# GNN kernel: LayerNorm prologue re-split over three engines, early Sqrt table use, accumulator clearing moved to VectorE, and final-stage staging merged onto ScalarE

A Trainium2 kernel in raw Bass, reviewed for correctness before it was run.

## The reference

~~~python
import numpy as np
import jax
import jax.numpy as jnp
def _softmax(x, axis=-1):
    return jax.nn.softmax(x, axis=axis)
def _gelu(x):
    return jax.nn.gelu(x, approximate=True)
def _silu(x):
    return jax.nn.silu(x)
def _sigmoid(x):
    return jax.nn.sigmoid(x)
def _layernorm(x, axis=-1, eps=1e-05):
    m = jnp.mean(x, axis=axis, keepdims=True)
    v = jnp.var(x, axis=axis, keepdims=True)
    return (x - m) / jnp.sqrt(v + eps)
def _scatter_add(tgt, idx, src, axis=0):
    return tgt.at[idx].add(src)
def _segment_sum(src, seg, n):
    return jax.ops.segment_sum(src, seg, n)
kernel_name = 'mk_gnn_preln_d1_gnn_r8_b88e6f'
def setup_inputs(seed: int=0):
    np.random.seed(seed)
    _w = jnp.asarray
    def _rec_inputs():
        import jax
        import jax.numpy as jnp
        _gk = jax.random.key(seed)
        x = -0.0005121 + 1.001 * jax.random.normal(jax.random.fold_in(_gk, 1), (12500, 64), jnp.float32)
        _s = jax.random.randint(jax.random.fold_in(_gk, 2), (100000,), 0, 12500, jnp.int32)
        _d = jax.random.randint(jax.random.fold_in(_gk, 3), (100000,), 0, 12500, jnp.int32)
        _loop = jnp.arange(12500, dtype=jnp.int32)
        src = jnp.concatenate([_s, _d, _loop])
        dst = jnp.concatenate([_d, _s, _loop])
        _o = jnp.argsort(dst, stable=True)
        src = src[_o]
        dst = dst[_o]
        edge_attr_64 = -9.77346e-05 + 0.999888 * jax.random.normal(jax.random.fold_in(_gk, 12), (212500, 64), jnp.float32)
        return (x, src, dst, edge_attr_64)
    x, src, dst, edge_attr_64 = _rec_inputs()
    def _L0_gnn_setup():
        import jax, jax.numpy as jnp
        import numpy as np
        N_NODES = 6250
        N_EDGES = 100000
        NODE_DIM = 64
        EDGE_DIM = 64
        OUT_DIM = 64
        key = jax.random.key(seed)
        ks = jax.random.split(key, 8)
        y = jax.random.normal(ks[0], (N_NODES, NODE_DIM), jnp.float32)
        edge_x = jax.random.normal(ks[1], (N_EDGES, EDGE_DIM), jnp.float32)
        src = jax.random.randint(ks[2], (N_EDGES,), 0, N_NODES, jnp.int32)
        dst = jax.random.randint(ks[3], (N_EDGES,), 0, N_NODES, jnp.int32)
        d_in = NODE_DIM + EDGE_DIM
        s = 1.0 / np.sqrt(d_in).astype(np.float32)
        W_pre = jax.random.uniform(ks[4], (d_in, d_in), jnp.float32, -s, s)
        b_pre = jax.random.uniform(ks[5], (d_in,), jnp.float32, -s, s)
        W_up = jax.random.uniform(ks[6], (d_in, OUT_DIM), jnp.float32, -s, s)
        b_up = jax.random.uniform(ks[7], (OUT_DIM,), jnp.float32, -s, s)
        return {'y': y, 'edge_x': edge_x, 'src': src, 'dst': dst, 'W_pre': W_pre, 'b_pre': b_pre, 'W_up': W_up, 'b_up': b_up}
    _L0_gnn_all = _L0_gnn_setup()
    _L0_gnn_in = {k: v for k, v in _L0_gnn_all.items() if k in ('W_pre', 'b_pre', 'W_up', 'b_up')}
    del _L0_gnn_all
    return {'x': x, 'src': src, 'dst': dst, 'edge_attr_64': edge_attr_64, 'L0_gnn_W_pre': _L0_gnn_in['W_pre'], 'L0_gnn_b_pre': _L0_gnn_in['b_pre'], 'L0_gnn_W_up': _L0_gnn_in['W_up'], 'L0_gnn_b_up': _L0_gnn_in['b_up']}
def reference(x, src, dst, edge_attr_64, L0_gnn_W_pre, L0_gnn_b_pre, L0_gnn_W_up, L0_gnn_b_up):
    import jax
    import jax.numpy as jnp
    def _L0_gnn_ref(y, edge_x, src, dst, W_pre, b_pre, W_up, b_up):
        import jax, jax.numpy as jnp
        import numpy as np
        N_NODES = 6250
        N_EDGES = 100000
        NODE_DIM = 64
        EDGE_DIM = 64
        OUT_DIM = 64
        msg_in = jnp.concatenate([y[src], edge_x], axis=1)
        msg = jax.nn.relu(msg_in @ W_pre + b_pre)
        num = y.shape[0]
        z_sum = jax.ops.segment_sum(msg, dst, num_segments=num)
        deg = jax.ops.segment_sum(jnp.ones(dst.shape, msg.dtype), dst, num_segments=num)
        z = z_sum / jnp.maximum(deg, 1.0)[:, None]
        h = jax.nn.relu(z @ W_up + b_up) + y
        return jnp.where(deg[:, None] > 0, h, y)
    h = jnp.maximum(_layernorm(x, axis=-1), 0.0)
    x = x + _L0_gnn_ref(h, edge_attr_64, src, dst, L0_gnn_W_pre, L0_gnn_b_pre, L0_gnn_W_up, L0_gnn_b_up)
    return x
_drawn_inputs = setup_inputs
def setup_inputs(seed=0):
    import zlib
    import numpy as np
    out = dict(_drawn_inputs(seed))
    spreads = {}
    factors = {'edge_attr_64': 3.412, 'L0_gnn_b_pre': 7.034}
    for name, (base, spread) in spreads.items():
        noise = np.random.default_rng([zlib.crc32(name.encode()), seed]).standard_normal(out[name].shape)
        drawn = base * np.exp(spread * noise) if base else spread * noise
        out[name] = jnp.asarray(drawn.astype(out[name].dtype))
    for name, factor in factors.items():
        out[name] = (out[name] * factor).astype(out[name].dtype)
    return out
~~~

## The kernel before

This version passed the check below.

~~~python
import concourse.bass as bass
from concourse import mybir
from contextlib import ExitStack
def gnn_kernel(nc, x, src, dst, edge, W_pre, b_pre, W_up, b_up, out):
    f32, bf16, i32 = mybir.dt.float32, mybir.dt.bfloat16, mybir.dt.int32
    ALU, ACT, AX = mybir.AluOpType, mybir.ActivationFunctionType, mybir.AxisListType
    N, D = x.shape
    E, DE = edge.shape
    F = D + DE
    P = 128
    EPS = 1e-5
    J = 4
    CHUNK = J * P
    CHUNKS = E // CHUNK
    U = 5
    STEPS = CHUNKS // U
    TAIL0 = CHUNKS * CHUNK
    TAIL = E - TAIL0
    WIN = 64
    assert STEPS * U == CHUNKS and STEPS <= P and 0 < TAIL <= P and F == P
    NP = 125
    NK = N // NP
    PIECES = 4
    KA = 17
    KP = NK // PIECES
    assert NP * NK == N and PIECES * KP == NK
    GE = 125
    GT = E // GE
    GN = 500
    GB = -(-N // GN)
    assert GE * GT == E
    ACCW = max(GB * GN, N + WIN)
    FK = 5
    FSTEPS = NK // FK
    C = D + 1
    assert FSTEPS * FK == NK
    src_steps = src[0:TAIL0].rearrange("(i e) -> i e", i=STEPS)
    dst_steps = dst[0:TAIL0].rearrange("(i e) -> i e", i=STEPS)
    edge_chunks = edge[0:TAIL0, :].rearrange("(c p j) f -> c p j f", p=P, j=J)
    x_nodes = x.rearrange("(p k) f -> p k f", k=NK)
    out_nodes = out.rearrange("(p k) f -> p k f", k=NK)
    h_table = nc.dram_tensor("h_table", [N, D], f32)
    h_table_nodes = h_table.rearrange("(p k) f -> p k f", k=NK)
    with ExitStack() as ctx:
        def sb(name, shape, dt=f32):
            return ctx.enter_context(nc.sbuf_tensor(name, shape, dt))
        def sem(name):
            return ctx.enter_context(nc.semaphore(name))
        ident = sb("ident", [P, P])
        ones = sb("ones", [P, 1])
        iota = sb("iota", [P, GN])
        eps = sb("eps", [P, 1])
        w_pre = sb("w_pre", [P, F])
        w_up = sb("w_up", [P, C])
        b_neg = sb("b_neg", [P, F])
        b_col = sb("b_col", [F, 1])
        b_wide = sb("b_wide", [F, P])
        b_up_all = sb("b_up_all", [P, D])
        b_last = sb("b_last", [P, C])
        x_sb = sb("x_sb", [NP, NK, D])
        stats = sb("stats", [NP, NK, 6])
        m_sum = sb("m_sum", [NP, NK])
        m_dif = sb("m_dif", [NP, NK])
        var = sb("var", [NP, NK])
        rstd = sb("rstd", [NP, NK])
        shift = sb("shift", [NP, NK])
        late = sb("late", [P, NK * D])
        h_nodes = late[0:NP, :].rearrange("p (k f) -> p k f", k=NK)
        base_f = sb("base_f", [STEPS, U])
        acc = sb("acc", [P, 2, ACCW])
        IDX = U * CHUNK
        src_f, dst_f = acc[0:STEPS, 0, 0:IDX], acc[0:STEPS, 0, IDX:2 * IDX]
        src_cols = sb("src_cols", [P, STEPS + 1, U, J], i32)
        rel_cols = sb("rel_cols", [P, STEPS, U, J])
        base_row = sb("base_row", [1, CHUNKS + 1], i32)
        base_ok = sb("base_ok", [1, CHUNKS + 1], i32)
        ext = sb("ext", [STEPS, 2])
        outside = sb("outside", [STEPS, 2])
        n_outside_f = sb("n_outside_f", [1, 1])
        n_outside = sb("n_outside", [1, 1], i32)
        comb = [sb(f"comb{u}", [P, J, F]) for u in range(U)]
        src_idx = [sb(f"src_idx{u}", [P, J], i32) for u in range(U)]
        onehot = [sb(f"onehot{u}", [P, J, WIN]) for u in range(U)]
        SLOT = [0, 1, 0, 1, 2]
        assert len(SLOT) == U
        comb_t = [sb(f"comb_t{b}", [F, J, P]) for b in range(3)]
        msg = [sb(f"msg{b}", [P, J, F]) for b in range(3)]
        deg_win = sb("deg_win", [P, WIN])
        tail_comb = sb("tail_comb", [TAIL, F])
        tail_src = sb("tail_src", [TAIL, 1], i32)
        tail_dst = sb("tail_dst", [TAIL, 2], i32)
        tail_dst_f = sb("tail_dst_f", [TAIL, 2])
        tail_rel = sb("tail_rel", [TAIL, 1])
        tail_out = sb("tail_out", [TAIL, 2])
        tail_onehot = sb("tail_onehot", [TAIL, WIN])
        g_dst = sb("g_dst", [GE, 1], i32)
        g_src = sb("g_src", [GE, 1], i32)
        g_dst_f = sb("g_dst_f", [GE, 1])
        g_onehot = comb[1][0:GE, :, :].rearrange("p j f -> p (j f)")[:, 0:GN]
        FS = 4
        assert FSTEPS % FS == 0
        sums, upd, res = [], [], []
        at = 0
        for s in range(FS):
            sums.append(late[:, at:at + 2 * FK * NP].rearrange("q (c k p) -> q c k p", c=2, k=FK))
            at += 2 * FK * NP
        for buffers in (upd, res):
            for s in range(2):
                buffers.append(late[0:NP, at:at + FK * D].rearrange("p (k f) -> p k f", k=FK))
                at += FK * D
        assert at <= NK * D
        deg_max = [sb(f"deg_max{s}", [NP, FK]) for s in range(2)]
        deg_inv = [sb(f"deg_inv{s}", [NP, FK]) for s in range(2)]
        bank = [ctx.enter_context(nc.psum_tensor(f"bank{i}", [P, 512], f32)) for i in range(8)]
        ps_t = bank[0:3]
        ps_m = bank[3:6]
        ps_w = [bank[6], bank[7], bank[6], bank[7], bank[6]]
        ps_cnt, ps_bias = bank[6], bank[3]
        ps_g = bank[6]
        ps_f = bank[0:4]
        src_banks, dst_banks = bank[0:4], bank[4:8]
        x_in = [sem(f"x_in{g}") for g in range(PIECES)]
        src_in, dst_in, base_in, tail_in, weights_in = (
            sem("src_in"), sem("dst_in"), sem("base_in"), sem("tail_in"), sem("weights_in"))
        consts_made, pool_prep, v_prep = sem("consts_made"), sem("pool_prep"), sem("v_prep")
        src_float, dst_float, dst_rel = sem("src_float"), sem("dst_float"), sem("dst_rel")
        src_turned, rel_turned = sem("src_turned"), sem("rel_turned")
        src_cols_done, rel_cols_done = sem("src_cols_done"), sem("rel_cols_done")
        var_done, std_done, scale_done = sem("var_done"), sem("std_done"), sem("scale_done")
        h_by_act, h_by_dve, h_stored = sem("h_by_act"), sem("h_by_dve"), sem("h_stored")
        acc_zero = sem("acc_zero")
        b_wide_made, bias_multiplied, bias_made = sem("b_wide_made"), sem("bias_multiplied"), sem("bias_made")
        out_cols, counted, flag_ready = sem("out_cols"), sem("counted"), sem("flag_ready")
        edge_in = [sem(f"edge_in{u}") for u in range(U)]
        h_in = [sem(f"h_in{u}") for u in range(U)]
        src_idx_set, gathers_begun = sem("src_idx_set"), sem("gathers_begun")
        turned, evacuated, multiplied = sem("turned"), sem("evacuated"), sem("multiplied")
        msg_ready, onehot_ready, summed, added = sem("msg_ready"), sem("onehot_ready"), sem("summed"), sem("added")
        deg_summed, deg_added = sem("deg_summed"), sem("deg_added")
        tail_h_in, xh_done = sem("tail_h_in"), sem("xh_done")
        g_in, g_h_in, g_turned, g_evac, g_mult = sem("g_in"), sem("g_h_in"), sem("g_turned"), sem("g_evac"), sem("g_mult")
        g_msg, g_hot, g_summed, g_added, g_dst_ready, g_next = (
            sem("g_msg"), sem("g_hot"), sem("g_summed"), sem("g_added"), sem("g_dst_ready"), sem("g_next"))
        acc_final = sem("acc_final")
        z_staged, deg_staged, projected, f_max, f_inv, upd_ready, res_ready = (
            sem("z_staged"), sem("deg_staged"), sem("projected"), sem("f_max"), sem("f_inv"), sem("upd_ready"),
            sem("res_ready"))
        stored = [sem("stored0"), sem("stored1")]
        DONE = CHUNKS + 1
        FLAG_MAX = 2 * STEPS + 2 * TAIL
        def node_piece(g):
            return slice(g * KP, (g + 1) * KP)
        block = ctx.enter_context(nc.Block())
        @block.sync
        def _(sp):
            for g in range(PIECES):
                sp.dma_start(x_sb[:, node_piece(g), :], x_nodes[:, node_piece(g), :]).then_inc(x_in[g], 16)
            def load_edges(i, u):
                sp.dma_start(comb[u][:, :, D:F],
                             edge_chunks[bass.ds(i * U + u, 1), :, :, :].rearrange("c p j f -> (c p) j f")
                             ).then_inc(edge_in[u], 16)
            for g in range(PIECES):
                sp.wait_ge(h_by_act, g + 1)
                sp.wait_ge(h_by_dve, g + 1)
                sp.dma_start(h_table_nodes[:, node_piece(g), :], h_nodes[:, node_piece(g), :]).then_inc(h_stored, 16)
            for u in range(U):
                load_edges(0, u)
            with sp.Fori(1, STEPS) as i:
                for u in range(U):
                    sp.wait_ge(turned, i * U + (u - U + 1))
                    load_edges(i, u)
            sp.wait_ge(flag_ready, 1)
            flag = sp.value_load(n_outside[0:1, 0:1], min_val=0, max_val=FLAG_MAX)
            with sp.If(flag > 0):
                with sp.Fori(0, GT) as t:
                    sp.wait_ge(g_next, t + 1)
                    sp.dma_start(g_dst[:, :], dst[bass.ds(t * GE, GE)].rearrange("(p a) -> p a", a=1)).then_inc(g_in, 16)
                    sp.dma_start(g_src[:, :], src[bass.ds(t * GE, GE)].rearrange("(p a) -> p a", a=1)).then_inc(g_in, 16)
                    sp.dma_start(comb[0][0:GE, 0, D:F], edge[bass.ds(t * GE, GE), :]).then_inc(g_in, 16)
            with sp.Else():
                sp.nop()
            with sp.Fori(0, FSTEPS // 2) as i:
                for s in range(2):
                    sp.wait_ge(res_ready, 2 * i + (s + 1))
                    sp.dma_start(out_nodes[:, bass.ds((2 * i + s) * FK, FK), :], res[s]).then_inc(stored[s], 16)
            for s in range(2):
                sp.wait_ge(stored[s], 16 * (FSTEPS // 2))
        @block.gpsimd
        def _(pool):
            steps = [0]
            def step(ins):
                steps[0] += 1
                ins.then_inc(pool_prep, 1)
                pool.wait_ge(pool_prep, steps[0])
            step(pool.memset(ident[:, :], 0.0))
            pool.affine_select(out=ident[:, :], in_=ident[:, :], compare_op=ALU.not_equal, fill=1.0,
                               base=0, pattern=[[-1, P]], channel_multiplier=1).then_inc(consts_made, 1)
            pool.iota(iota[:, :], pattern=[[1, GN]], base=0, channel_multiplier=0,
                      allow_small_or_imprecise_dtypes=True).then_inc(consts_made, 1)
            pool.memset(acc[:, 1, :], 0.0).then_inc(acc_zero, 1)
            pool.wait_ge(dst_float, 1)
            step(pool.tensor_copy(base_f[:, :], dst_f.rearrange("i (u e) -> i u e", u=U)[:, :, 0]))
            for u in range(U):
                part = dst_f[:, u * CHUNK:(u + 1) * CHUNK]
                pool.tensor_scalar(part, part, base_f[:, u:u + 1], None, ALU.subtract).then_inc(dst_rel, 1)
            pool.memset(acc[:, 0, 2 * IDX:ACCW], 0.0).then_inc(acc_zero, 1)
            def gather(u):
                pool.sem_inc(gathers_begun, 1)
                for j in range(J):
                    pool.indirect_dma_start(
                        out=comb[u][:, j, 0:D], out_offset=None, in_=h_table[:, :],
                        in_offset=bass.IndirectOffsetOnAxis(ap=src_idx[u][:, j:j + 1], axis=0),
                        bounds_check=N - 1).then_inc(h_in[u], 16)
            pool.wait_ge(h_stored, 16 * PIECES)
            for u in range(U):
                pool.wait_ge(src_idx_set, u + 1)
                gather(u)
            with pool.Fori(1, STEPS) as i:
                for u in range(U):
                    pool.wait_ge(src_idx_set, i * U + (u + 1))
                    pool.wait_ge(turned, i * U + (u - U + 1))
                    gather(u)
            pool.wait_ge(tail_in, 16 * 4)
            pool.indirect_dma_start(
                out=tail_comb[:, 0:D], out_offset=None, in_=h_table[:, :],
                in_offset=bass.IndirectOffsetOnAxis(ap=tail_src[:, 0:1], axis=0),
                bounds_check=N - 1).then_inc(tail_h_in, 16)
            pool.wait_ge(flag_ready, 1)
            flag = pool.value_load(n_outside[0:1, 0:1], min_val=0, max_val=FLAG_MAX)
            with pool.If(flag > 0):
                with pool.Fori(0, GT) as t:
                    pool.wait_ge(g_in, 48 * t + 48)
                    pool.sem_inc(gathers_begun, 1)
                    pool.indirect_dma_start(
                        out=comb[0][0:GE, 0, 0:D], out_offset=None, in_=h_table[:, :],
                        in_offset=bass.IndirectOffsetOnAxis(ap=g_src[:, 0:1], axis=0),
                        bounds_check=N - 1).then_inc(g_h_in, 16)
            with pool.Else():
                pool.nop()
            deg_by_node = acc[:, 1, 0:N].rearrange("q (p k) -> q k p", k=NK)
            def stage(m, s, first):
                if not first:
                    pool.wait_ge(projected, m - (FS - 1))
                pool.tensor_copy(sums[s][:, 1, :, :], deg_by_node[:, bass.ds(m * FK, FK), :]).then_inc(deg_staged, 1)
            def finish(m, s, first):
                pool.wait_ge(upd_ready, m + 1)
                if not first:
                    pool.wait_ge(stored[s % 2], 8 * (m - s % 2))
                pool.tensor_tensor(res[s % 2], upd[s % 2], x_sb[:, bass.ds(m * FK, FK), :], ALU.add
                                   ).then_inc(res_ready, 1)
            pool.wait_ge(acc_final, 1)
            for s in range(FS):
                stage(s, s, True)
                if s >= 2:
                    finish(s - 2, s - 2, True)
            with pool.Fori(1, FSTEPS // FS) as i:
                for s in range(FS):
                    stage(i * FS + s, s, False)
                    finish(i * FS + (s - 2), s, False)
            for s in range(2):
                finish(FSTEPS - 2 + s, s, False)
        @block.scalar
        def _(act):
            act.dma_start(src_f.bitcast(i32), src_steps).then_inc(src_in, 16)
            act.dma_start(dst_f.bitcast(i32), dst_steps).then_inc(dst_in, 16)
            act.dma_start(w_pre[:, :], W_pre).then_inc(weights_in, 16)
            act.dma_start(w_up[:, 0:D], W_up).then_inc(weights_in, 16)
            act.dma_start(b_up_all[:, :], b_up.rearrange("(a f) -> a f", a=1).broadcast_to([P, D])).then_inc(weights_in, 16)
            act.dma_start(b_neg[:, :], b_pre.rearrange("(a f) -> a f", a=1).broadcast_to([P, F])).then_inc(weights_in, 16)
            act.dma_start(b_col[:, :], b_pre.rearrange("(f a) -> f a", a=1)).then_inc(weights_in, 16)
            act.wait_ge(src_in, 16)
            act.activation(src_f, src_f.bitcast(i32), ACT.Copy).then_inc(src_float, 1)
            act.wait_ge(dst_in, 16)
            act.activation(dst_f, dst_f.bitcast(i32), ACT.Copy).then_inc(dst_float, 1)
            for g in range(PIECES + 1):
                if g < PIECES:
                    ks = node_piece(g)
                    act.wait_ge(var_done, g + 1)
                    act.activation(rstd[:, ks], var[:, ks], ACT.Sqrt, scale=1.0 / D, bias=eps[0:NP, 0:1]
                                   ).then_inc(std_done, 1)
                if g > 0:
                    act.wait_ge(scale_done, g)
                    for k in range((g - 1) * KP, (g - 1) * KP + KA):
                        last = act.activation(h_nodes[:, k, :], x_sb[:, k, :], ACT.Relu,
                                              scale=rstd[:, k:k + 1], bias=shift[:, k:k + 1])
                    last.then_inc(h_by_act, 1)
            per_bank = U * J // 4
            src_flat = src_cols[:, 0:STEPS, :, :].rearrange("p i u j -> p i (u j)")
            for q in range(4):
                act.wait_ge(src_turned, q + 1)
                act.activation(src_flat[:, :, q * per_bank:(q + 1) * per_bank],
                               src_banks[q][:, 0:per_bank * STEPS].rearrange("p (m i) -> p i m", m=per_bank),
                               ACT.Copy).then_inc(src_cols_done, 1)
            act.wait_ge(src_cols_done, 4 + 1)
            for u in range(U):
                act.activation(src_idx[u][:, :], src_cols[:, 0, u, :], ACT.Copy).then_inc(src_idx_set, 1)
            with nc.allow_non_contiguous_dma(reason="one index of each chunk"):
                act.dma_start(base_row[:, 0:CHUNKS],
                              dst[0:TAIL0].rearrange("(a c e) -> a c e", a=1, e=CHUNK)[:, :, 0]).then_inc(base_in, 16)
            act.dma_start(base_row[:, CHUNKS:CHUNKS + 1], dst[TAIL0:TAIL0 + 1].rearrange("(a b) -> a b", a=1)
                          ).then_inc(base_in, 16)
            act.dma_start(tail_src[:, :], src[TAIL0:E].rearrange("(p a) -> p a", a=1)).then_inc(tail_in, 16)
            act.dma_start(tail_dst[:, 0:1], dst[TAIL0:E].rearrange("(p a) -> p a", a=1)).then_inc(tail_in, 16)
            act.dma_start(tail_dst[:, 1:2], dst[TAIL0:TAIL0 + 1].rearrange("(p a) -> p a", a=1).broadcast_to([TAIL, 1])
                          ).then_inc(tail_in, 16)
            act.dma_start(tail_comb[:, D:F], edge[TAIL0:E, :]).then_inc(tail_in, 16)
            def chunk(i, u):
                n = i * U + u
                act.wait_ge(turned, n + 1)
                act.activation(src_idx[u][:, :], src_cols[:, bass.ds(i + 1, 1), u, :].rearrange("p a j -> p (a j)"),
                               ACT.Copy).then_inc(src_idx_set, 1)
                if not isinstance(i, int) or u >= 2:
                    act.wait_ge(multiplied, n - 1)
                act.activation(comb_t[SLOT[u]][:, :, :], ps_t[SLOT[u]][:, :].rearrange("p (j e) -> p j e", j=J), ACT.Copy
                               ).then_inc(evacuated, 1)
            for u in range(U):
                chunk(0, u)
            with act.Fori(1, STEPS) as i:
                for u in range(U):
                    chunk(i, u)
            act.wait_ge(turned, DONE)
            act.activation(comb_t[SLOT[0]][:, 0, 0:TAIL], ps_t[SLOT[0]][:, 0:TAIL], ACT.Copy).then_inc(evacuated, 1)
            act.wait_ge(flag_ready, 1)
            flag = act.value_load(n_outside[0:1, 0:1], min_val=0, max_val=FLAG_MAX)
            with act.If(flag > 0):
                with act.Fori(0, GT) as t:
                    act.wait_ge(g_turned, t + 1)
                    act.activation(comb_t[0][:, 0, 0:GE], ps_t[0][:, 0:GE], ACT.Copy).then_inc(g_evac, 1)
            with act.Else():
                act.nop()
            z_by_node = acc[:, 0, 0:N].rearrange("q (p k) -> q k p", k=NK)
            def stage(m, s, first):
                if not first:
                    act.wait_ge(projected, m - (FS - 1))
                act.activation(sums[s][:, 0, :, :], z_by_node[:, bass.ds(m * FK, FK), :], ACT.Copy).then_inc(z_staged, 1)
            act.wait_ge(acc_final, 1)
            for s in range(FS):
                stage(s, s, True)
            with act.Fori(1, FSTEPS // FS) as i:
                for s in range(FS):
                    stage(i * FS + s, s, False)
        @block.tensor
        def _(pe):
            pe.wait_ge(consts_made, 2)
            def turn_indices(values, banks, done):
                per_bank = U * J // 4
                for q in range(4):
                    for m in range(per_bank):
                        u, j = divmod(q * per_bank + m, J)
                        last = pe.transpose(banks[q][:, m * STEPS:(m + 1) * STEPS],
                                            values[:, u * CHUNK + j:(u + 1) * CHUNK:J], ident[0:STEPS, 0:STEPS])
                    last.then_inc(done, 1)
            pe.wait_ge(src_float, 1)
            turn_indices(src_f, src_banks, src_turned)
            pe.wait_ge(dst_rel, U)
            turn_indices(dst_f, dst_banks, rel_turned)
            pe.wait_ge(weights_in, 16 * 5)
            pe.wait_ge(b_wide_made, 1)
            pe.wait_ge(src_cols_done, 4 + 1)
            pe.matmul(ps_bias[:, 0:D], b_wide[:, :], w_up[:, 0:D], start=True, stop=True).then_inc(bias_multiplied, 1)
            pe.wait_ge(out_cols, 1)
            pe.wait_ge(rel_cols_done, 4)
            pe.matmul(ps_cnt[0:1, 0:2], ones[0:STEPS, 0:1], outside[:, :], start=True, stop=False)
            pe.matmul(ps_cnt[0:1, 0:2], ones[0:TAIL, 0:1], tail_out[:, :], start=False, stop=True).then_inc(counted, 1)
            pe.wait_ge(bias_made, 1)
            pe.wait_ge(flag_ready, 1)
            def turn(i, u):
                pe.wait_ge(edge_in[u], 16 * i + 16)
                pe.wait_ge(h_in[u], 16 * J * i + 16 * J)
                for j in range(J):
                    last = pe.transpose(ps_t[SLOT[u]][:, j * P:(j + 1) * P], comb[u][:, j, :], ident[:, :])
                last.then_inc(turned, 1)
            def multiply(u, n):
                pe.wait_ge(evacuated, n + 1)
                for j in range(J):
                    last = pe.matmul(ps_m[SLOT[u]][:, j * F:(j + 1) * F], comb_t[SLOT[u]][:, j, :], w_pre[:, :],
                                     start=True, stop=True)
                last.then_inc(multiplied, 1)
            def sum_window(u, n, first):
                pe.wait_ge(msg_ready, n + 1)
                pe.wait_ge(onehot_ready, n + 1)
                if not first:
                    pe.wait_ge(added, n if u == 0 else n - 1)
                for j in range(J):
                    last = pe.matmul(ps_w[u][:, 0:WIN], msg[SLOT[u]][:, j, :], onehot[u][:, j, :],
                                     start=(j == 0), stop=(j == J - 1))
                last.then_inc(summed, 1)
            for u in range(U):
                turn(0, u)
                if u >= 1:
                    multiply(u - 1, u - 1)
                if u >= 2:
                    sum_window(u - 2, u - 2, u < 4)
            with pe.Fori(1, STEPS) as i:
                for u in range(U):
                    n = i * U + u
                    turn(i, u)
                    multiply((u - 1) % U, n - 1)
                    sum_window((u - 2) % U, n - 2, False)
            pe.wait_ge(tail_in, 16 * 4)
            pe.wait_ge(tail_h_in, 16)
            pe.transpose(ps_t[SLOT[0]][:, 0:TAIL], tail_comb[:, :], ident[0:TAIL, 0:TAIL]).then_inc(turned, 1)
            multiply(U - 1, CHUNKS - 1)
            sum_window(U - 2, CHUNKS - 2, False)
            pe.wait_ge(evacuated, DONE)
            pe.matmul(ps_m[SLOT[0]][0:TAIL, 0:F], comb_t[SLOT[0]][:, 0, 0:TAIL], w_pre[:, :], start=True, stop=True
                      ).then_inc(multiplied, 1)
            sum_window(U - 1, CHUNKS - 1, False)
            pe.wait_ge(msg_ready, DONE)
            pe.wait_ge(added, CHUNKS)
            pe.matmul(ps_w[0][:, 0:WIN], msg[SLOT[0]][0:TAIL, 0, :], tail_onehot[:, :], start=True, stop=True
                      ).then_inc(summed, 1)
            flag = pe.value_load(n_outside[0:1, 0:1], min_val=0, max_val=FLAG_MAX)
            with pe.If(flag > 0):
                with pe.Fori(0, GT) as t:
                    pe.wait_ge(g_in, 48 * t + 48)
                    pe.wait_ge(g_h_in, 16 * t + 16)
                    pe.transpose(ps_t[0][:, 0:GE], comb[0][0:GE, 0, :], ident[0:GE, 0:GE]).then_inc(g_turned, 1)
                    pe.wait_ge(g_evac, t + 1)
                    pe.matmul(ps_m[0][0:GE, 0:F], comb_t[0][:, 0, 0:GE], w_pre[:, :], start=True, stop=True
                              ).then_inc(g_mult, 1)
                    with pe.Fori(0, GB) as b:
                        pe.wait_ge(g_msg, t + 1)
                        pe.wait_ge(g_hot, t * GB + b + 1)
                        pe.matmul(ps_g[:, 0:GN], msg[0][0:GE, 0, :], g_onehot, start=True, stop=True).then_inc(g_summed, 1)
            with pe.Else():
                pe.nop()
            def project(m, s, first):
                pe.wait_ge(z_staged, m + 1)
                pe.wait_ge(deg_staged, m + 1)
                if not first:
                    pe.wait_ge(upd_ready, m - (FS - 1))
                for k in range(FK):
                    o = ps_f[s][0:NP, k * C:(k + 1) * C]
                    pe.matmul(o, sums[s][:, 0, k, :], w_up[:, :], start=True, stop=False)
                    last = pe.matmul(o, sums[s][:, 1, k, :], b_last[:, :], start=False, stop=True)
                last.then_inc(projected, 1)
            for s in range(FS):
                project(s, s, True)
            with pe.Fori(1, FSTEPS // FS) as i:
                for s in range(FS):
                    project(i * FS + s, s, False)
        @block.vector
        def _(dve):
            steps = [0]
            def step(ins):
                steps[0] += 1
                ins.then_inc(v_prep, 1)
                dve.wait_ge(v_prep, steps[0])
            dve.memset(w_up[:, D:C], 0.0)
            dve.memset(b_last[:, D:C], 1.0)
            dve.memset(ones[:, :], 1.0)
            dve.memset(src_cols[:, STEPS, :, :], 0).then_inc(src_cols_done, 1)
            step(dve.memset(eps[:, :], EPS))
            def statistics(g):
                ks = node_piece(g)
                dve.wait_ge(x_in[g], 16)
                for k in range(g * KP, (g + 1) * KP):
                    last = dve.bn_stats(stats[:, k, :], x_sb[:, k, :])
                step(last)
                dve.tensor_tensor(m_sum[:, ks], stats[:, ks, 1], stats[:, ks, 4], ALU.add)
                dve.tensor_tensor(m_dif[:, ks], stats[:, ks, 1], stats[:, ks, 4], ALU.subtract)
                step(dve.tensor_tensor(var[:, ks], stats[:, ks, 2], stats[:, ks, 5], ALU.add))
                step(dve.tensor_tensor(m_dif[:, ks], m_dif[:, ks], m_dif[:, ks], ALU.mult))
                dve.scalar_tensor_tensor(out=var[:, ks], in0=m_dif[:, ks], scalar=D / 4.0, in1=var[:, ks],
                                         op0=ALU.mult, op1=ALU.add).then_inc(var_done, 1)
            def normalize(g):
                ks = node_piece(g)
                mine = slice(g * KP + KA, (g + 1) * KP)
                dve.wait_ge(std_done, g + 1)
                step(dve.reciprocal(rstd[:, ks], rstd[:, ks]))
                dve.scalar_tensor_tensor(out=shift[:, ks], in0=m_sum[:, ks], scalar=-0.5, in1=rstd[:, ks],
                                         op0=ALU.mult, op1=ALU.mult).then_inc(scale_done, 1)
                dve.wait_ge(scale_done, g + 1)
                for k in range(g * KP + KA, (g + 1) * KP):
                    last = dve.tensor_scalar(h_nodes[:, k, :], x_sb[:, k, :], rstd[:, k:k + 1], shift[:, k:k + 1],
                                             ALU.mult, ALU.add)
                step(last)
                dve.tensor_scalar(h_nodes[:, mine, :], h_nodes[:, mine, :], 0.0, None, ALU.max).then_inc(h_by_dve, 1)
            for g in range(PIECES + 1):
                if g < PIECES:
                    statistics(g)
                if g > 0:
                    normalize(g - 1)
            dve.wait_ge(dst_rel, U)
            step(dve.tensor_reduce(ext[:, 0:1], dst_f, AX.X, ALU.max))
            step(dve.tensor_reduce(ext[:, 1:2], dst_f, AX.X, ALU.min))
            dve.tensor_scalar(outside[:, 0:1], ext[:, 0:1], float(WIN), None, ALU.is_ge)
            dve.tensor_scalar(outside[:, 1:2], ext[:, 1:2], 0.0, None, ALU.is_lt)
            per_bank = U * J // 4
            rel_flat = rel_cols[:, :, :, :].rearrange("p i u j -> p i (u j)")
            for q in range(4):
                dve.wait_ge(rel_turned, q + 1)
                dve.tensor_copy(rel_flat[:, :, q * per_bank:(q + 1) * per_bank],
                                dst_banks[q][:, 0:per_bank * STEPS].rearrange("p (m i) -> p i m", m=per_bank)
                                ).then_inc(rel_cols_done, 1)
            dve.wait_ge(rel_cols_done, 4)
            dve.wait_ge(consts_made, 2)
            dve.wait_ge(tail_in, 16 * 4)
            step(dve.tensor_copy(tail_dst_f[:, :], tail_dst[:, :]))
            step(dve.tensor_tensor(tail_rel[:, :], tail_dst_f[:, 0:1], tail_dst_f[:, 1:2], ALU.subtract))
            dve.tensor_scalar(tail_out[:, 0:1], tail_rel[:, :], float(WIN), None, ALU.is_ge)
            dve.tensor_scalar(tail_out[:, 1:2], tail_rel[:, :], 0.0, None, ALU.is_lt).then_inc(out_cols, 1)
            step(dve.tensor_scalar(tail_onehot[:, :], iota[0:TAIL, 0:WIN], tail_rel[:, 0:1], None, ALU.is_equal))
            dve.wait_ge(weights_in, 16 * 5)
            dve.tensor_copy(b_wide[:, :], b_col[:, 0:1].broadcast_to([F, P])).then_inc(b_wide_made, 1)
            step(dve.tensor_scalar(b_neg[:, :], b_neg[:, :], -1.0, None, ALU.mult))
            dve.wait_ge(base_in, 32)
            step(dve.tensor_scalar(base_ok[:, :], base_row[:, :], 0.0, float(N - 1), ALU.max, ALU.min))
            dve.wait_ge(bias_multiplied, 1)
            dve.tensor_tensor(b_last[:, 0:D], ps_bias[:, 0:D], b_up_all[:, :], ALU.add).then_inc(bias_made, 1)
            dve.wait_ge(counted, 1)
            step(dve.tensor_reduce(n_outside_f[:, :], ps_cnt[0:1, 0:2], AX.X, ALU.add))
            dve.tensor_copy(n_outside[:, :], n_outside_f[:, :]).then_inc(flag_ready, 1)
            dve.wait_ge(src_turned, 4)
            step(dve.memset(acc[:, 0, 0:2 * IDX], 0.0))
            dve.wait_ge(acc_zero, 2)
            def one_hot(i, u):
                rel = rel_cols[:, bass.ds(i, 1), u, :].rearrange("p a j -> p (a j)")
                dve.tensor_tensor(onehot[u][:, :, :],
                                  iota[:, 0:WIN].unsqueeze(1).broadcast_to([P, J, WIN]),
                                  rel.unsqueeze(2).broadcast_to([P, J, WIN]), ALU.is_equal).then_inc(onehot_ready, 1)
            def message(u, n):
                dve.wait_ge(multiplied, n + 1)
                dve.tensor_tensor(msg[SLOT[u]][:, :, :], ps_m[SLOT[u]][:, :].rearrange("p (j f) -> p j f", j=J),
                                  b_neg[:, :].unsqueeze(1).broadcast_to([P, J, F]), ALU.max).then_inc(msg_ready, 1)
            def add_window(u, n):
                base = dve.value_load(base_ok[0:1, bass.ds(n, 1)], min_val=0, max_val=N - 1)
                z, deg = acc[:, 0, bass.ds(base, WIN)], acc[:, 1, bass.ds(base, WIN)]
                if not isinstance(n, int) or n > 0:
                    dve.wait_ge(added, n)
                    dve.wait_ge(deg_added, n)
                dve.wait_ge(onehot_ready, n + 1)
                dve.tensor_reduce(deg_win[:, :], onehot[u][:, :, :].rearrange("p j w -> p w j"), AX.X, ALU.add
                                  ).then_inc(deg_summed, 1)
                dve.wait_ge(summed, n + 1)
                dve.tensor_tensor(z, z, ps_w[u][:, 0:WIN], ALU.add).then_inc(added, 1)
                dve.wait_ge(deg_summed, n + 1)
                dve.tensor_tensor(deg, deg, deg_win[:, :], ALU.add).then_inc(deg_added, 1)
            def add_x(u):
                ks = slice(u * NK // U, (u + 1) * NK // U)
                dve.tensor_tensor(x_sb[:, ks, :], x_sb[:, ks, :], h_nodes[:, ks, :], ALU.add).then_inc(xh_done, 1)
            dve.wait_ge(h_by_act, PIECES)
            for u in range(U):
                one_hot(0, u)
                if u >= 1:
                    message(u - 1, u - 1)
                if u >= 2:
                    add_window(u - 2, u - 2)
                add_x(u)
            with dve.Fori(1, STEPS) as i:
                for u in range(U):
                    n = i * U + u
                    one_hot(i, u)
                    message((u - 1) % U, n - 1)
                    add_window((u - 2) % U, n - 2)
            message(U - 1, CHUNKS - 1)
            add_window(U - 2, CHUNKS - 2)
            dve.wait_ge(multiplied, DONE)
            dve.tensor_tensor(msg[SLOT[0]][0:TAIL, 0, :], ps_m[SLOT[0]][0:TAIL, 0:F], b_neg[0:TAIL, :], ALU.max
                              ).then_inc(msg_ready, 1)
            add_window(U - 1, CHUNKS - 1)
            base = dve.value_load(base_ok[0:1, CHUNKS:CHUNKS + 1], min_val=0, max_val=N - 1)
            dve.wait_ge(summed, DONE)
            dve.wait_ge(added, CHUNKS)
            dve.wait_ge(deg_added, CHUNKS)
            z, deg = acc[:, 0, bass.ds(base, WIN)], acc[0:TAIL, 1, bass.ds(base, WIN)]
            dve.tensor_tensor(z, z, ps_w[0][:, 0:WIN], ALU.add).then_inc(added, 1)
            dve.tensor_tensor(deg, deg, tail_onehot[:, :], ALU.add).then_inc(deg_added, 1)
            dve.wait_ge(added, DONE)
            dve.wait_ge(deg_added, DONE)
            dve.wait_ge(xh_done, U)
            flag = dve.value_load(n_outside[0:1, 0:1], min_val=0, max_val=FLAG_MAX)
            with dve.If(flag > 0):
                dve.memset(acc[:, :, :], 0.0).then_inc(g_next, 1)
                dve.wait_ge(g_next, 1)
                with dve.Fori(0, GT) as t:
                    dve.wait_ge(g_in, 48 * t + 48)
                    dve.tensor_copy(g_dst_f[:, :], g_dst[:, :]).then_inc(g_dst_ready, 1)
                    dve.wait_ge(g_mult, t + 1)
                    dve.tensor_tensor(msg[0][0:GE, 0, :], ps_m[0][0:GE, 0:F], b_neg[0:GE, :], ALU.max).then_inc(g_msg, 1)
                    with dve.Fori(0, GB) as b:
                        m = t * GB + b
                        dve.wait_ge(g_dst_ready, m + t + 1)
                        dve.tensor_scalar(g_onehot, iota[0:GE, :], g_dst_f[:, 0:1], None, ALU.is_equal).then_inc(g_hot, 1)
                        dve.wait_ge(g_hot, m + 1)
                        dve.tensor_scalar(g_dst_f[:, :], g_dst_f[:, :], float(GN), None, ALU.subtract).then_inc(g_dst_ready, 1)
                        z, deg = acc[:, 0, bass.ds(b * GN, GN)], acc[0:GE, 1, bass.ds(b * GN, GN)]
                        dve.tensor_tensor(deg, deg, g_onehot, ALU.add).then_inc(g_added, 1)
                        dve.wait_ge(g_summed, m + 1)
                        dve.tensor_tensor(z, z, ps_g[:, 0:GN], ALU.add).then_inc(g_added, 1)
                        dve.wait_ge(g_added, 2 * m + 2)
                    dve.sem_inc(g_next, 1)
            with dve.Else():
                dve.nop()
            dve.sem_inc(acc_final, 1)
            def scale(m, s, first):
                t = s % 2
                dve.wait_ge(projected, m + 1)
                o = ps_f[s][0:NP, 0:FK * C].rearrange("p (k c) -> p k c", k=FK)
                dve.tensor_scalar(deg_max[t][:, :], o[:, :, D], 1.0, None, ALU.max).then_inc(f_max, 1)
                dve.wait_ge(f_max, m + 1)
                dve.reciprocal(deg_inv[t][:, :], deg_max[t][:, :]).then_inc(f_inv, 1)
                dve.wait_ge(f_inv, m + 1)
                if not first:
                    dve.wait_ge(res_ready, m - 1)
                dve.scalar_tensor_tensor(out=upd[t], in0=o[:, :, 0:D], scalar=0.0,
                                         in1=deg_inv[t][:, :].unsqueeze(2).broadcast_to([NP, FK, D]),
                                         op0=ALU.max, op1=ALU.mult).then_inc(upd_ready, 1)
            for s in range(FS):
                scale(s, s, s < 2)
            with dve.Fori(1, FSTEPS // FS) as i:
                for s in range(FS):
                    scale(i * FS + s, s, False)
_INS = ['x', 'src', 'dst', 'edge_attr_64', 'L0_gnn_W_pre', 'L0_gnn_b_pre', 'L0_gnn_W_up', 'L0_gnn_b_up']
_OUTS = [((12500, 64), 'float32')]
def kernel(**inputs):
    import numpy as _np
    import concourse.bacc as _bacc
    from concourse import mybir as _mybir
    from concourse.bass_utils import run_bass_kernel_spmd as _run
    nc = _bacc.Bacc("TRN2", target_bir_lowering=False, num_devices=1)
    arrays, args = {}, []
    for name in _INS:
        a = _np.ascontiguousarray(inputs[name])
        arrays[f"in_{name}_dram"] = a
        args.append(nc.dram_tensor(f"in_{name}_dram", a.shape, _mybir.dt.from_np(a.dtype), kind="ExternalInput").ap())
    for i, (shape, dtype) in enumerate(_OUTS):
        dt = _mybir.dt.from_np(_np.dtype(dtype))
        args.append(nc.dram_tensor(f"out_{i}_dram", shape, dt, kind="ExternalOutput").ap())
    gnn_kernel(nc, *args)
    r = _run(nc, [arrays], core_ids=[0])
    return r.results[0]["out_0_dram"]
~~~

## The change

The change rebalances the start and end of the kernel. Each 25-slot piece of the normalized node features is now divided 12/4/9 between ScalarE, GpSimd and VectorE, the `dst` conversion waits until the first piece has been normalized, and a small Sqrt on `eps` loads the activation table early. VectorE clears the whole feature-sum plane of `acc` in one memset. In the final stage one ScalarE copy stages both the feature sums and the degrees, so GpSimd only performs the residual adds.

~~~diff
--- before.py
+++ after.py
@@ -20,9 +20,9 @@
     assert STEPS * U == CHUNKS and STEPS <= P and 0 < TAIL <= P and F == P
     NP = 125
     NK = N // NP
     PIECES = 4
-    KA = 17
+    KA, KG = 12, 4
     KP = NK // PIECES
     assert NP * NK == N and PIECES * KP == NK
     GE = 125
     GT = E // GE
@@ -48,9 +48,9 @@
             return ctx.enter_context(nc.semaphore(name))
         ident = sb("ident", [P, P])
         ones = sb("ones", [P, 1])
         iota = sb("iota", [P, GN])
-        eps = sb("eps", [P, 1])
+        eps, eps_root = sb("eps", [P, 1]), sb("eps_root", [P, 1])
         w_pre = sb("w_pre", [P, F])
         w_up = sb("w_up", [P, C])
         b_neg = sb("b_neg", [P, F])
         b_col = sb("b_col", [F, 1])
@@ -126,9 +126,9 @@
         src_float, dst_float, dst_rel = sem("src_float"), sem("dst_float"), sem("dst_rel")
         src_turned, rel_turned = sem("src_turned"), sem("rel_turned")
         src_cols_done, rel_cols_done = sem("src_cols_done"), sem("rel_cols_done")
         var_done, std_done, scale_done = sem("var_done"), sem("std_done"), sem("scale_done")
-        h_by_act, h_by_dve, h_stored = sem("h_by_act"), sem("h_by_dve"), sem("h_stored")
+        h_by_act, h_by_dve, h_by_pool, h_stored = sem("h_by_act"), sem("h_by_dve"), sem("h_by_pool"), sem("h_stored")
         acc_zero = sem("acc_zero")
         b_wide_made, bias_multiplied, bias_made = sem("b_wide_made"), sem("bias_multiplied"), sem("bias_made")
         out_cols, counted, flag_ready = sem("out_cols"), sem("counted"), sem("flag_ready")
         edge_in = [sem(f"edge_in{u}") for u in range(U)]
@@ -141,11 +141,10 @@
         g_in, g_h_in, g_turned, g_evac, g_mult = sem("g_in"), sem("g_h_in"), sem("g_turned"), sem("g_evac"), sem("g_mult")
         g_msg, g_hot, g_summed, g_added, g_dst_ready, g_next = (
             sem("g_msg"), sem("g_hot"), sem("g_summed"), sem("g_added"), sem("g_dst_ready"), sem("g_next"))
         acc_final = sem("acc_final")
-        z_staged, deg_staged, projected, f_max, f_inv, upd_ready, res_ready = (
-            sem("z_staged"), sem("deg_staged"), sem("projected"), sem("f_max"), sem("f_inv"), sem("upd_ready"),
-            sem("res_ready"))
+        staged, projected, f_max, f_inv, upd_ready, res_ready = (
+            sem("staged"), sem("projected"), sem("f_max"), sem("f_inv"), sem("upd_ready"), sem("res_ready"))
         stored = [sem("stored0"), sem("stored1")]
         DONE = CHUNKS + 1
         FLAG_MAX = 2 * STEPS + 2 * TAIL
         def node_piece(g):
@@ -160,8 +159,9 @@
                              edge_chunks[bass.ds(i * U + u, 1), :, :, :].rearrange("c p j f -> (c p) j f")
                              ).then_inc(edge_in[u], 16)
             for g in range(PIECES):
                 sp.wait_ge(h_by_act, g + 1)
+                sp.wait_ge(h_by_pool, g + 1)
                 sp.wait_ge(h_by_dve, g + 1)
                 sp.dma_start(h_table_nodes[:, node_piece(g), :], h_nodes[:, node_piece(g), :]).then_inc(h_stored, 16)
             for u in range(U):
                 load_edges(0, u)
@@ -197,14 +197,24 @@
                                base=0, pattern=[[-1, P]], channel_multiplier=1).then_inc(consts_made, 1)
             pool.iota(iota[:, :], pattern=[[1, GN]], base=0, channel_multiplier=0,
                       allow_small_or_imprecise_dtypes=True).then_inc(consts_made, 1)
             pool.memset(acc[:, 1, :], 0.0).then_inc(acc_zero, 1)
+            def normalize(g):
+                ks = slice(g * KP + KA, g * KP + KA + KG)
+                pool.wait_ge(scale_done, g + 1)
+                h = h_nodes[:, ks, :]
+                step(pool.tensor_tensor(h, x_sb[:, ks, :], rstd[:, ks].unsqueeze(2).broadcast_to([NP, KG, D]), ALU.mult))
+                step(pool.tensor_tensor(h, h, shift[:, ks].unsqueeze(2).broadcast_to([NP, KG, D]), ALU.add))
+                pool.tensor_scalar(h, h, 0.0, None, ALU.max).then_inc(h_by_pool, 1)
+            normalize(0)
+            normalize(1)
             pool.wait_ge(dst_float, 1)
             step(pool.tensor_copy(base_f[:, :], dst_f.rearrange("i (u e) -> i u e", u=U)[:, :, 0]))
             for u in range(U):
                 part = dst_f[:, u * CHUNK:(u + 1) * CHUNK]
                 pool.tensor_scalar(part, part, base_f[:, u:u + 1], None, ALU.subtract).then_inc(dst_rel, 1)
-            pool.memset(acc[:, 0, 2 * IDX:ACCW], 0.0).then_inc(acc_zero, 1)
+            normalize(2)
+            normalize(3)
             def gather(u):
                 pool.sem_inc(gathers_begun, 1)
                 for j in range(J):
                     pool.indirect_dma_start(
@@ -236,30 +246,19 @@
                         in_offset=bass.IndirectOffsetOnAxis(ap=g_src[:, 0:1], axis=0),
                         bounds_check=N - 1).then_inc(g_h_in, 16)
             with pool.Else():
                 pool.nop()
-            deg_by_node = acc[:, 1, 0:N].rearrange("q (p k) -> q k p", k=NK)
-            def stage(m, s, first):
-                if not first:
-                    pool.wait_ge(projected, m - (FS - 1))
-                pool.tensor_copy(sums[s][:, 1, :, :], deg_by_node[:, bass.ds(m * FK, FK), :]).then_inc(deg_staged, 1)
             def finish(m, s, first):
                 pool.wait_ge(upd_ready, m + 1)
                 if not first:
                     pool.wait_ge(stored[s % 2], 8 * (m - s % 2))
                 pool.tensor_tensor(res[s % 2], upd[s % 2], x_sb[:, bass.ds(m * FK, FK), :], ALU.add
                                    ).then_inc(res_ready, 1)
-            pool.wait_ge(acc_final, 1)
-            for s in range(FS):
-                stage(s, s, True)
-                if s >= 2:
-                    finish(s - 2, s - 2, True)
-            with pool.Fori(1, FSTEPS // FS) as i:
-                for s in range(FS):
-                    stage(i * FS + s, s, False)
-                    finish(i * FS + (s - 2), s, False)
             for s in range(2):
-                finish(FSTEPS - 2 + s, s, False)
+                finish(s, s, True)
+            with pool.Fori(1, FSTEPS // 2) as i:
+                for s in range(2):
+                    finish(2 * i + s, s, False)
         @block.scalar
         def _(act):
             act.dma_start(src_f.bitcast(i32), src_steps).then_inc(src_in, 16)
             act.dma_start(dst_f.bitcast(i32), dst_steps).then_inc(dst_in, 16)
@@ -267,12 +266,12 @@
             act.dma_start(w_up[:, 0:D], W_up).then_inc(weights_in, 16)
             act.dma_start(b_up_all[:, :], b_up.rearrange("(a f) -> a f", a=1).broadcast_to([P, D])).then_inc(weights_in, 16)
             act.dma_start(b_neg[:, :], b_pre.rearrange("(a f) -> a f", a=1).broadcast_to([P, F])).then_inc(weights_in, 16)
             act.dma_start(b_col[:, :], b_pre.rearrange("(f a) -> f a", a=1)).then_inc(weights_in, 16)
+            act.wait_ge(v_prep, 1)
+            act.activation(eps_root[:, :], eps[:, :], ACT.Sqrt)
             act.wait_ge(src_in, 16)
             act.activation(src_f, src_f.bitcast(i32), ACT.Copy).then_inc(src_float, 1)
-            act.wait_ge(dst_in, 16)
-            act.activation(dst_f, dst_f.bitcast(i32), ACT.Copy).then_inc(dst_float, 1)
             for g in range(PIECES + 1):
                 if g < PIECES:
                     ks = node_piece(g)
                     act.wait_ge(var_done, g + 1)
@@ -283,8 +282,11 @@
                     for k in range((g - 1) * KP, (g - 1) * KP + KA):
                         last = act.activation(h_nodes[:, k, :], x_sb[:, k, :], ACT.Relu,
                                               scale=rstd[:, k:k + 1], bias=shift[:, k:k + 1])
                     last.then_inc(h_by_act, 1)
+                if g == 1:
+                    act.wait_ge(dst_in, 16)
+                    act.activation(dst_f, dst_f.bitcast(i32), ACT.Copy).then_inc(dst_float, 1)
             per_bank = U * J // 4
             src_flat = src_cols[:, 0:STEPS, :, :].rearrange("p i u j -> p i (u j)")
             for q in range(4):
                 act.wait_ge(src_turned, q + 1)
@@ -327,13 +329,13 @@
                     act.wait_ge(g_turned, t + 1)
                     act.activation(comb_t[0][:, 0, 0:GE], ps_t[0][:, 0:GE], ACT.Copy).then_inc(g_evac, 1)
             with act.Else():
                 act.nop()
-            z_by_node = acc[:, 0, 0:N].rearrange("q (p k) -> q k p", k=NK)
+            by_node = acc[:, :, 0:N].rearrange("q c (p k) -> q c k p", k=NK)
             def stage(m, s, first):
                 if not first:
                     act.wait_ge(projected, m - (FS - 1))
-                act.activation(sums[s][:, 0, :, :], z_by_node[:, bass.ds(m * FK, FK), :], ACT.Copy).then_inc(z_staged, 1)
+                act.activation(sums[s], by_node[:, :, bass.ds(m * FK, FK), :], ACT.Copy).then_inc(staged, 1)
             act.wait_ge(acc_final, 1)
             for s in range(FS):
                 stage(s, s, True)
             with act.Fori(1, FSTEPS // FS) as i:
@@ -425,10 +427,9 @@
                         pe.matmul(ps_g[:, 0:GN], msg[0][0:GE, 0, :], g_onehot, start=True, stop=True).then_inc(g_summed, 1)
             with pe.Else():
                 pe.nop()
             def project(m, s, first):
-                pe.wait_ge(z_staged, m + 1)
-                pe.wait_ge(deg_staged, m + 1)
+                pe.wait_ge(staged, m + 1)
                 if not first:
                     pe.wait_ge(upd_ready, m - (FS - 1))
                 for k in range(FK):
                     o = ps_f[s][0:NP, k * C:(k + 1) * C]
@@ -465,15 +466,15 @@
                 dve.scalar_tensor_tensor(out=var[:, ks], in0=m_dif[:, ks], scalar=D / 4.0, in1=var[:, ks],
                                          op0=ALU.mult, op1=ALU.add).then_inc(var_done, 1)
             def normalize(g):
                 ks = node_piece(g)
-                mine = slice(g * KP + KA, (g + 1) * KP)
+                mine = slice(g * KP + KA + KG, (g + 1) * KP)
                 dve.wait_ge(std_done, g + 1)
                 step(dve.reciprocal(rstd[:, ks], rstd[:, ks]))
                 dve.scalar_tensor_tensor(out=shift[:, ks], in0=m_sum[:, ks], scalar=-0.5, in1=rstd[:, ks],
                                          op0=ALU.mult, op1=ALU.mult).then_inc(scale_done, 1)
                 dve.wait_ge(scale_done, g + 1)
-                for k in range(g * KP + KA, (g + 1) * KP):
+                for k in range(g * KP + KA + KG, (g + 1) * KP):
                     last = dve.tensor_scalar(h_nodes[:, k, :], x_sb[:, k, :], rstd[:, k:k + 1], shift[:, k:k + 1],
                                              ALU.mult, ALU.add)
                 step(last)
                 dve.tensor_scalar(h_nodes[:, mine, :], h_nodes[:, mine, :], 0.0, None, ALU.max).then_inc(h_by_dve, 1)
@@ -512,10 +513,10 @@
             dve.wait_ge(counted, 1)
             step(dve.tensor_reduce(n_outside_f[:, :], ps_cnt[0:1, 0:2], AX.X, ALU.add))
             dve.tensor_copy(n_outside[:, :], n_outside_f[:, :]).then_inc(flag_ready, 1)
             dve.wait_ge(src_turned, 4)
-            step(dve.memset(acc[:, 0, 0:2 * IDX], 0.0))
-            dve.wait_ge(acc_zero, 2)
+            step(dve.memset(acc[:, 0, :], 0.0))
+            dve.wait_ge(acc_zero, 1)
             def one_hot(i, u):
                 rel = rel_cols[:, bass.ds(i, 1), u, :].rearrange("p a j -> p (a j)")
                 dve.tensor_tensor(onehot[u][:, :, :],
                                   iota[:, 0:WIN].unsqueeze(1).broadcast_to([P, J, WIN]),
@@ -540,8 +541,9 @@
             def add_x(u):
                 ks = slice(u * NK // U, (u + 1) * NK // U)
                 dve.tensor_tensor(x_sb[:, ks, :], x_sb[:, ks, :], h_nodes[:, ks, :], ALU.add).then_inc(xh_done, 1)
             dve.wait_ge(h_by_act, PIECES)
+            dve.wait_ge(h_by_pool, PIECES)
             for u in range(U):
                 one_hot(0, u)
                 if u >= 1:
                     message(u - 1, u - 1)
~~~

## The check

The check is the build for the chip, then a run in the instruction-level simulator with its race detector on. The run must end, and the outputs must be finite and agree with the reference within bounds. The ways it can end:

A. it passes
B. a data race: two accesses to the same memory (SBUF, PSUM or DRAM) that nothing orders, a PSUM bank conflict among them
C. a semaphore race: a wait that different increments can meet, or an increment or clear that is not ordered with a wait and can change what the wait sees
D. deadlock or hang: instructions wait on each other for ever, whether the build finds the cycle, the simulator stops, or the run times out
E. NaN or inf turns up in an output or on the way
F. wrong values: finite, but they differ from the reference by more than the check allows
G. a read of memory that was never written or still holds another tile's data, or an access out of bounds
H. the build refuses the kernel: no space, an operand or instruction that the hardware rules do not allow, or a check of the builder such as low-precision accumulation
I. the chip stops the program with an error

## The review, before the run

**Feature table `h_nodes` (in `late`).** Per piece, ScalarE writes slots 0–11, GpSimd 12–15 and VectorE 16–24. With `KP` = 25 this is complete and disjoint.
- GpSimd waits for `scale_done, g + 1`. VectorE posts that after `step(dve.reciprocal(...))`, so `rstd`, `shift` and, through `x_in[g]`, `x_sb` are all ready.
- - The first two GpSimd operations go through `step`, and the third posts `h_by_pool`. `pool_prep` reaches 10 in program order with one incrementer.
- SP waits for all three producers before it stores a piece.
- `add_x` overwrites `x_sb` and reads `h_nodes`. `dve.wait_ge(h_by_pool, PIECES)` closes both hazards against GpSimd.

**Prologue order and deadlock.** GpSimd runs `normalize(0)` and `normalize(1)`, then waits for `dst_float`.
- ScalarE posts `std_done` 2 at g = 1, before its Relu block and the `dst_in` wait. VectorE can therefore post `scale_done` 2 without GpSimd.
- VectorE first depends on GpSimd at `dst_rel, U`, after all four of its normalizations. `normalize(2)` and `normalize(3)` on GpSimd then find `scale_done` rising freely. No cycle exists.

**Early Sqrt.** `act.wait_ge(v_prep, 1)` relies on the eps memset being VectorE's first `step`, and it is: the earlier memsets carry no `v_prep`. VectorE is the only incrementer and waits for each step. `eps_root` has one writer and no reader. The call relies on the default zero bias with Sqrt, which the earlier version never did; this is a small builder risk.

**`acc` plane 0.** `src_f` and `dst_f` occupy columns 0–5119. Before the full memset VectorE has waited for `dst_rel` 5, `rel_turned` 4 and `src_turned` 4, and its own reductions went through `step`. Every reader and writer of those columns is finished. Columns 5120–12563 have no earlier user now that GpSimd's memset is gone. `acc_zero` gets one increment (plane 1) against a wait of 1. The memset itself is stepped before any window add.

**Merged staging.** `by_node` sliced by `bass.ds(m * FK, FK)` is [128, 2, 5, 125], and `sums[s]` has the same shape. The input has three free dimensions with steps 12564, 1 and 100. The SBUF page of the Trainium skill describes operands as a start address plus step/count pairs with a 16-bit step, and 12564 fits. The c dimension steps along the partition, not across partitions. This new access pattern deserves the least trust, because the old copies had only two free dimensions.
- `staged` gets 20 increments, and PE waits for m + 1.
- Reuse of a slot waits for `projected` ≥ m − 3, so projection m − 4 has read it.

**GpSimd final stage.** m = 2i + s for i in 1..9, plus 0 and 1 outside the loop, gives all 20 steps.
- The wait `8 * (m - s % 2)` equals 16i, exactly i stores on `stored[s]`.
- VectorE waits for `res_ready` ≥ m − 1 before it reuses `upd[t]`. SP waits for 2i + s + 1. The counts agree.
- GpSimd no longer waits for `acc_final`, but `upd_ready` comes from VectorE after `xh_done` 5 and after `acc_final`. Writing `res` into `late` and reading the summed `x_sb` are both ordered.
- ScalarE's writes of `sums` over old `h_nodes` bytes follow `acc_final`. That is after `add_x`, after all three producers, and, through the gathers, after `h_stored`.

**PSUM.** Projection into banks 0–3 still follows `evacuated` DONE and `msg_ready` DONE on PE. Nothing there changed.

**Resources.** One semaphore is added and two become one, so the count is unchanged. SBUF use is roughly 207,000 bytes per partition against about 212,992 usable, and `eps_root` adds only a few bytes.

**Numerics.** GpSimd computes x·rstd + shift and then max with 0 in fp32, the same formula as VectorE. Degree staging is an exact fp32 copy.

Chances: A 0.90, B 0.03, C 0.01, D 0.01, E 0.005, F 0.01, G 0.005, H 0.025, I 0.005.

Forecast: A

## The result

The version passed the check.

## Why

The run shows that the build accepted the kernel and that the simulator found no fault. It does not show which lines carried that; the rest is read from the code.

**Three writers of `h_nodes`.** With `KA, KG = 12, 4` and `KP` = 25, ScalarE writes slots 0–11 of a piece, GpSimd 12–15 and VectorE 16–24.
- GpSimd starts on `pool.wait_ge(scale_done, g + 1)`. VectorE posts that after the stepped reciprocal, from the instruction that writes `shift`.
- SP stores a piece only after the added `sp.wait_ge(h_by_pool, g + 1)`. Without it, the store could read GpSimd's slots before they are written.
- `dve.wait_ge(h_by_pool, PIECES)` covers `add_x`, which reads `h_nodes` and overwrites the `x_sb` that GpSimd reads.

**Order of the prologue.** GpSimd runs `normalize(0)` and `normalize(1)` before `pool.wait_ge(dst_float, 1)`.
- `normalize(1)` needs `scale_done` 2, and VectorE needs `std_done` 2 for that.
- ScalarE posts `std_done` 2 at the top of its trip g = 1. The Relus of piece 0 and the `dst` conversion come later in that trip.
- VectorE's first wait that depends on GpSimd is `dve.wait_ge(dst_rel, U)`, after its whole normalization loop.

So nothing waits in a circle. Had VectorE waited for `dst_rel` before `normalize(1)`, GpSimd and VectorE would have blocked each other.

**Clearing `acc`.** GpSimd's memset of columns 5120–12563 is gone, and `step(dve.memset(acc[:, 0, :], 0.0))` covers the whole plane.
- Columns 0–5119 held `src_f` and `dst_f`. VectorE has by then waited for `dst_rel` 5, `rel_turned` 4 and `src_turned` 4, so every other engine is done with them.
- One `acc_zero` increment remains, and the wait was lowered to 1. Left at 2, it would never be met. With the old memset range, columns from 5120 on would have been read unwritten.

**Merged staging.** `acc[:, :, 0:N].rearrange("q c (p k) -> q c k p", k=NK)` sliced by `bass.ds(m * FK, FK)` has shape [128, 2, 5, 125], the shape of `sums[s]`. Its free steps are 12564, 1 and 100, all inside the partition. `staged` rises 4 + 4·4 = 20 times against waits of `m + 1`. Slot reuse waits for `projected` at m − 3, so projection m − 4 has finished reading. A wait one lower would let the copy overwrite operands still being read.

**GpSimd's last stage.** Its own `acc_final` wait is gone, but `upd_ready` implies it: `acc_final`, then `staged`, `projected` and `upd_ready`. VectorE posts `acc_final` after `dve.wait_ge(xh_done, U)`, so `x_sb` already holds x + h. The trips give m = 0 to 19, and `8 * (m - s % 2)` is 16i at m = 2i + s, exactly i earlier stores on that semaphore.

**Early Sqrt.** `act.wait_ge(v_prep, 1)` is met only by the first `step` on VectorE, the `eps` memset. A stepped instruction placed before that memset would have met the wait too early.

**Not settled.** Nothing printed says whether `flag > 0` was taken, so the fallback branch counts as not run. No timing is shown, so whether the new split is faster is also open.

## On a chip

The pass leaves open the speed: whether the early Sqrt hides the table load, and whether GpSimd's two-input normalization slows VectorE (the SBUF page of the Trainium skill says the two engines share a port pair). ScalarE's accuracy on silicon also needs a chip run. No chip run is shown.

## The review in hindsight

The forecast was right. The step that decided it was "VectorE first depends on GpSimd at `dst_rel, U`, after all four of its normalizations", with the companion remark that ScalarE posts `std_done` 2 before its `dst_in` wait. Together they rule out a circle in the new prologue order of ScalarE, VectorE and GpSimd.

The second decisive step was replacing the deleted `acc_final` wait on GpSimd by `upd_ready`, with `xh_done` named for the in-place `x_sb`.

The two doubts it kept were the default bias of the Sqrt and the third free dimension of the staging copy. The build and run accepted both. One small gap is that it did not treat the `flag > 0` branch; that branch still ends in the same `acc_final`, so the changed tail is ordered in the same way there.

## What to carry to other kernels

When a share of work moves to another engine, list every consumer of the buffer and check that each has a wait on the new writer or a wait that implies it, including a later in-place overwrite of its inputs. When an initializing write moves, check the covered range and the semaphore count together. When a wait is deleted, name the later wait that implies it and trace the chain back. When work is inserted ahead of an engine's existing wait, follow the other engines in program order to be sure none needs this engine first.
